# A change to a kernel

A Trainium2 kernel in Tile for eight cores. Each change is traced through the code before it is run; then its result is given, and at the end why.

## The inputs

From the reference program:

~~~python
kernel_name = 'mk_seq_postln_d2_jaxref_r8_812db2'
~~~

The reference program's inputs, by name, type and shape, before any split over the cores:

~~~text
L0_attn_x: bfloat16 [4, 512, 512]
L0_attn_wq: bfloat16 [512, 4096]
L0_attn_wk: bfloat16 [512, 1024]
L0_attn_wv: bfloat16 [512, 1024]
L0_attn_wo: bfloat16 [4096, 512]
L0_ffn_w12: bfloat16 [1024, 512]
L0_ffn_b12: bfloat16 [1024]
L0_ffn_w3: bfloat16 [512, 512]
L0_ffn_b3: bfloat16 [512]
L1_attn_w_attn: bfloat16 [512, 1536]
L1_attn_b_attn: bfloat16 [1536]
L1_attn_w_proj: bfloat16 [512, 512]
L1_attn_b_proj: bfloat16 [512]
L1_ffn_w12: bfloat16 [1024, 512]
L1_ffn_b12: bfloat16 [1024]
L1_ffn_w3: bfloat16 [512, 512]
L1_ffn_b3: bfloat16 [512]
~~~

## The kernel

This version passes the check below.

~~~python
import math
import ml_dtypes
import numpy as np
import concourse.bass as bass
import concourse.tile as tile
from concourse import mybir
from concourse.libnrt import (
    TRN2_NUM_CORES_PER_NODE,
    PhysicalAddress,
    get_dma_mask_from_physical,
    logical_to_physical_core_id,
)
BF = mybir.dt.bfloat16
F32 = mybir.dt.float32
ACTF = mybir.ActivationFunctionType
OP = mybir.AluOpType
PE, ACT, DVE, POOL, SP = (
    mybir.EngineType.PE,
    mybir.EngineType.Activation,
    mybir.EngineType.DVE,
    mybir.EngineType.Pool,
    mybir.EngineType.SP,
)
EPS = 1e-5
C8 = ("core_a", "core_b", "hbm")
def input_shard_spec():
    spec = {"L0_attn_x": (("core_a", "core_b"), None, None), "L0_attn_wo": ("hbm", None)}
    for n in "qkv":
        spec[f"L0_attn_w{n}"] = (None, "hbm")
    for l in range(2):
        spec[f"L{l}_ffn_w12"] = (C8, None)
        spec[f"L{l}_ffn_w3"] = (C8, None)
    return spec
def _consts():
    half = 64
    inv = 10000.0 ** (-np.arange(half, dtype=np.float64) / half)
    pos = np.arange(512, dtype=np.float64)
    ang = pos[None, :] * inv[:, None]
    cos = np.tile(np.cos(ang), (2, 1))
    sin = np.tile(np.sin(ang), (2, 1))
    i = np.arange(128)
    low = (i[:, None] <= i[None, :]).astype(np.float64)
    upp = (i[:, None] > i[None, :]).astype(np.float64)
    slopes = (2.0 ** (-0.25)) ** np.arange(1, 33, dtype=np.float64)
    def wtab(delta):
        return np.exp(slopes[None, :] * (i[:, None] + delta - 64.0))
    bf, fp = [], []
    off = {}
    for par in range(2):
        sg = np.concatenate([sin[:64], -sin[64:]], 0)
        parts = [
            ("ident", np.eye(128)), ("cos", cos), ("sin", sg),
            ("low", low), ("upp", upp),
            ("w0", wtab(0)), ("w3", wtab(-384 if par == 0 else -128)),
            ("w4", wtab(-256)), ("w5F", wtab(-128) * par), ("w5L", wtab(-128) * (1 - par)),
        ]
        o = 0
        for n, a in parts:
            off[n] = (o, a.shape[1])
            o += a.shape[1]
        bf.append(np.concatenate([a for _, a in parts], 1))
        vm = np.zeros((128, 4))
        for v in range(4):
            vm[:, v] = ((i % 64) // 16 == v) / 16.0
        fparts = [("vm", vm), ("sa", np.full((128, 1), 1.0 - par)), ("sb", np.full((128, 1), float(par))),
                  ("mhalf", np.full((128, 1), -0.5))]
        o = 0
        for n, a in fparts:
            off[n] = (o, a.shape[1])
            o += a.shape[1]
        fp.append(np.concatenate([a for _, a in fparts], 1))
    ex = []
    for par in range(2):
        blocks = (0, 1, 2, 3) if par == 0 else (1, 0, None, 2)
        tabs = []
        for qb in ((0, 3) if par == 0 else (1, 2)):
            for kb in blocks:
                rel = (i[None, :] - i[:, None] + ((kb or 0) - qb) * 128).astype(np.float64)
                tabs.append(np.where((rel <= 0) & (kb is not None), rel, -1e30))
        tabs.append(np.tile(slopes[None, :], (128, 1)))
        tabs.append((i[:, None] // 16 == np.arange(8)[None, :]).astype(np.float64))
        ex.append(np.concatenate(tabs, 1))
    off["ex"] = np.stack(ex).astype(np.float32)
    return (np.stack(bf).astype(np.float32).astype(ml_dtypes.bfloat16),
            np.stack(fp).astype(np.float32), off)
def kernel(tc: tile.TileContext, ins: dict, outs: list) -> None:
    nc = tc.nc
    out = outs[0]
    cbf, cfp, off = _consts()
    cbf_d = nc.inline_tensor(cbf, name="cbf")
    cfp_d = nc.inline_tensor(cfp, name="cfp")
    NB, NF = cbf.shape[2], cfp.shape[2]
    cex_d = nc.inline_tensor(off["ex"], name="cex")
    pid = nc.partition_id()
    par = pid % 2
    from contextlib import ExitStack
    with ExitStack() as ctx:
        sb = ctx.enter_context(tc.tile_pool(name="sb", bufs=1))
        wk2 = ctx.enter_context(tc.tile_pool(name="wk2", bufs=2))
        class Banks:
            def __init__(self, *pools):
                self.pools, self.n = list(pools), 0
            def tile(self, shape, dtype, name="b"):
                self.n += 1
                return self.pools[self.n % len(self.pools)].tile(shape, dtype, name=name)
        pso = Banks(ctx.enter_context(tc.tile_pool(name="pso", bufs=1, space=bass.MemoryType.PSUM)))
        class Turns:
            def __init__(self, pool, **banks):
                self.pool, self.banks, self.n = pool, banks, {}
            def tile(self, shape, dtype, name):
                n = self.n[name] = (self.n.get(name, -1) + 1) % self.banks[name]
                return self.pool.tile(shape, dtype, name=f"{name}{n}")
        ps_cm = tc.tile_pool(name="ps", bufs=1, space=bass.MemoryType.PSUM)
        ps = Turns(ps_cm.__enter__(), pj=2, s=2, po=3)
        l0w = ctx.enter_context(tc.tile_pool(name="l0w", bufs=1))
        l0_cm = tc.tile_pool(name="l0", bufs=1)
        l0 = Turns(l0_cm.__enter__(), rq=2, ru=2, rw_=2, pt0_=3, pt1_=3, an=2)
        l0a_cm = tc.tile_pool(name="l0a", bufs=1)
        l0a = l0a_cm.__enter__()
        x = ins["L0_attn_x"]
        xs = l0a.tile([128, 4, 512], BF, name="xs")
        cb = sb.tile([128, NB], BF, name="cb")
        cf = sb.tile([128, NF], F32, name="cf")
        def cst(n):
            o, w = off[n]
            return (cf if n in ("vm", "sa", "sb", "mhalf") else cb)[:, o:o + w]
        c1 = off["cos"][0]
        junk = sb.tile([128, 512], BF, name="junk")
        nc.vector.memset(junk[:], 0.0)
        early = sb.tile([128, 1], F32, name="early")
        c2 = off["low"][0]
        wk = l0a.tile([128, 4, 512], BF, name="wk")
        wv = l0a.tile([128, 4, 512], BF, name="wv")
        wq = [l0a.tile([128, 4, 512], BF, name=f"wq{g}") for g in range(4)]
        wo = l0w.tile([128, 16, 512], BF, name="wo")
        nc.scalar.dma_start(out=cb[:, 0:c1], in_=cbf_d[0, :, 0:c1])
        nc.scalar.activation(early[:], junk[:, 0:1], ACTF.Exp)
        for j in range(2):
            nc.sync.dma_start(out=xs[:, 2 * j:2 * j + 2, :],
                                              in_=x[0, j * 256:(j + 1) * 256, :].rearrange("(a i) c -> i a c", a=2))
        def halves(dst, src, eng, i):
            eng.dma_start(out=dst[:, :, i * 256:(i + 1) * 256], in_=src[:, i * 256:(i + 1) * 256].rearrange("(k i) c -> i k c", i=128))
        halves(wk, ins["L0_attn_wk"], nc.sync, 0)
        halves(wq[0], ins["L0_attn_wq"], nc.sync, 0)
        nc.sync.dma_start(out=cb[:, c1:c2], in_=cbf_d[0, :, c1:c2])
        halves(wq[0], ins["L0_attn_wq"], nc.sync, 1)
        nc.sync.dma_start(out=wv[:], in_=ins["L0_attn_wv"].rearrange("(k i) c -> i k c", i=128))
        halves(wk, ins["L0_attn_wk"], nc.sync, 1)
        nc.sync.dma_start(out=cb[:, c2:NB], in_=cbf_d[bass.ds(par, 1), :, c2:NB].rearrange("a p n -> (a p) n"))
        nc.sync.dma_start(out=cf[:], in_=cfp_d[bass.ds(par, 1), :, :].rearrange("a p n -> (a p) n"))
        for g in range(1, 4):
            nc.sync.dma_start(out=wq[g][:], in_=ins["L0_attn_wq"][:, g * 512:(g + 1) * 512].rearrange("(k i) c -> i k c", i=128))
        xo = sb.tile([128, 2, 512], BF, name="xo")
        for i in range(2):
            nc.sync.dma_start(out=xo[:, i, :], in_=x[0, bass.ds((256 + par * 128) if i else 128 - par * 128, 128), :])
        ident = cst("ident")
        wn = l0a.tile([128, 2, 2, 512], BF, name="wn")
        for l in range(2):
            nc.sync.dma_start(out=wn[:, l, 0, :], in_=ins[f"L{l}_ffn_w12"][:, :])
            nc.sync.dma_start(out=wn[0:64, l, 1, :], in_=ins[f"L{l}_ffn_w3"][:, :])
        nc.sync.dma_start(out=wo[:], in_=ins["L0_attn_wo"].rearrange("(h d) c -> d h c", d=128))
        brow = sb.tile([128, 3, 512], BF, name="brow")
        nc.gpsimd.memset(brow[:], 0.0)
        bb = sb.tile([128, 3, 512], BF, name="bb")
        b2c = sb.tile([128, 2, 4], BF, name="b2c")
        b2f = sb.tile([128, 2, 4], F32, name="b2f")
        onesrow = sb.tile([128, 128], BF, name="onesrow")
        nc.gpsimd.memset(onesrow[:], 1.0)
        wap = sb.tile([128, 4, 2048], BF, name="wap")
        bqk = sb.tile([128, 4], BF, name="bqk")
        bqkf = sb.tile([128, 4], F32, name="bqkf")
        for l in range(2):
            nc.sync.dma_start(out=brow[0:1, l, :], in_=ins[f"L{l}_ffn_b12"][None, 0:512])
            nc.sync.dma_start(out=bb[:, 2 * l, :], in_=ins[f"L{l}_ffn_b3"][None, :].to_broadcast((128, 512)))
            with nc.allow_non_contiguous_dma(reason="bias columns"):
                nc.sync.dma_start(out=b2c[:, l, :], in_=ins[f"L{l}_ffn_b12"][512:1024].rearrange("(t i) -> i t", i=128))
        nc.sync.dma_start(out=wap[:, :, 0:1536], in_=ins["L1_attn_w_attn"].rearrange("(k i) c -> i k c", i=128))
        with nc.allow_non_contiguous_dma(reason="bias columns"):
            nc.sync.dma_start(out=bqk[:], in_=ins["L1_attn_b_attn"][0:512].rearrange("(t i) -> i t", i=128))
        nc.sync.dma_start(out=brow[0:1, 2, :], in_=ins["L1_attn_b_attn"][1024:1536][None, :])
        nc.sync.dma_start(out=bb[:, 1, :], in_=ins["L1_attn_b_proj"][None, :].to_broadcast((128, 512)))
        nc.sync.dma_start(out=wap[:, :, 1536:2048], in_=ins["L1_attn_w_proj"].rearrange("(k i) c -> i k c", i=128))
        nc.gpsimd.tensor_copy(bqkf[:], bqk[:])
        nc.gpsimd.tensor_copy(b2f[:], b2c[:])
        x1 = sb.tile([128, 2, 512], BF, name="x1")
        x2 = sb.tile([128, 2, 512], BF, name="x2")
        x3 = sb.tile([128, 2, 512], BF, name="x3")
        x4 = sb.tile([128, 2, 512], BF, name="x4")
        wsh = sb.tile([128, 2, 768], BF, name="wsh")
        wall = sb.tile([128, 8, 1536], BF, name="wall")
        def mm(o, a, b, start, stop, **kw):
            return nc.tensor.matmul(o, a, b, start=start, stop=stop, **kw)
        def ln_sums(psum, halves):
            st = wk2.tile([128, 2, 6], F32, name="lnst")
            n = 512 // halves
            for i in range(halves):
                nc.vector.bn_stats(st[:, i, :], psum[:, i * n:(i + 1) * n])
            return psum, st, halves
        def ln_stats(psum, halves=1, sums=None, neg=False):
            psum, st, halves = sums or ln_sums(psum, halves)
            mv = wk2.tile([128, 2], F32, name="lnmv")
            rs = wk2.tile([128, 1], F32, name="lnrs")
            nc.vector.bn_aggr(mv[:], st[:, 0:halves, :].rearrange("p a s -> p (a s)"))
            nc.vector.tensor_scalar(mv[:, 1:2], mv[:, 1:2], EPS, None, op0=OP.add)
            nc.gpsimd.tensor_tensor(rs[:], mv[:, 1:2], cst("mhalf"), op=OP.pow)
            if neg:
                nm = wk2.tile([128, 1], F32, name="lnnm")
                nc.vector.tensor_scalar(nm[:], mv[:, 0:1], -1.0, None, op0=OP.mult)
                return psum, nm, rs
            return psum, mv, rs
        def ln_apply(h, dst):
            psum, mv, rs = h
            nc.vector.tensor_scalar(dst, psum, mv[:, 0:1], rs[:], op0=OP.subtract, op1=OP.mult)
        def ln_apply_act(h, dst):
            psum, nm, rs = h
            sh = wk2.tile([128, 1], F32, name="lnsh")
            nc.gpsimd.tensor_tensor(sh[:], nm[:], rs[:], op=OP.mult)
            nc.scalar.activation(dst, psum, ACTF.Identity, scale=rs[:], bias=sh[:])
        def ok_count(oks, n, pool=None, name="o"):
            cnt = (pool or pso).tile([128, n], F32, name=name)
            for i, ok in enumerate(oks):
                mm(cnt[0:1, :], onesrow[:, 0:1], ok, i == 0, i == len(oks) - 1)
            return cnt, 128.0 * len(oks)
        def all_ok(count):
            cnt, full = count
            n = cnt.shape[1]
            each = wk2.tile([1, n], F32, name="each")
            total = wk2.tile([1, 1], F32, name="total")
            bad = wk2.tile([1, 1], mybir.dt.int32, name="bad")
            nc.scalar.activation(each[:], cnt[0:1, :], ACTF.Copy, accum_out=total[:])
            nc.scalar.activation(bad[:], total[:], ACTF.Copy, scale=-1.0, bias=full * n)
            return bad
        NODE = TRN2_NUM_CORES_PER_NODE
        def phys(node4):
            return [logical_to_physical_core_id(lg, node4, trn_type="TRN2") for lg in range(NODE)]
        same = phys(0) == phys(1)
        def arms(engines):
            for arm in tc.SwitchCoreId(engines, n=NODE if same else 4 * NODE):
                table = phys(arm.node_id_4 & 1)
                me = arm.pa.phys
                lg = table.index(me)
                yield lg % 8, me, table[lg - lg % 8:lg - lg % 8 + 8]
        def pair_exchange(pieces, outs_):
            with tc.collective(replica_groups=[list(range(8))], shared_outs=outs_, sems=1, alternate_barrier_sems=True) as cc:
                for r, me, chip in arms([POOL]):
                    to = chip[r ^ 1]
                    mask = get_dma_mask_from_physical(me, to)
                    assert bin(mask).count("1") == 16, hex(mask)
                    pa = PhysicalAddress.from_phys(to)
                    cc.remote_dma_fused([bass.RemoteDMATransfer(dma_engine_mask=mask, pieces=[
                        ([a], [bass.Dst(d, rid=pa.rid, pnc=pa.pnc, write_sem=cc.sems[0].sem)]) for a, d in pieces(r)])])
                cc.wait_inc(cc.sems[0], 16, acquire=outs_)
        part = sb.tile([128, 2, 512], BF, name="part")
        rx = sb.tile([128, 2, 512], BF, name="rx")
        xT = l0a.tile([128, 4, 512], BF, name="xT")
        def warm(dst, n, cols=512):
            for _ in range(n):
                mm(dst[:, 0:cols], junk[:, 0:128], junk[:, 0:cols], True, True)
        with tc.manual_schedule(engines={PE, ACT, DVE}):
            warm(pso.tile([128, 512], F32, name="o"), 6)
            for j in range(4):
                tp = ps.tile([128, 4, 128], BF, name="pj" if j % 2 == 0 else "s")
                for k in range(4):
                    nc.tensor.transpose(tp[:, k, :], xs[:, j, k * 128:(k + 1) * 128], ident)
                nc.vector.tensor_copy(xT[:, :, j * 128:(j + 1) * 128], tp[:])
        v1 = l0w.tile([128, 4, 4, 129], BF, name="v1")
        nc.gpsimd.memset(v1[:, :, :, 128], 1.0)
        at = l0w.tile([128, 4, 4, 4, 128], BF, name="at")
        kr = l0w.tile([128, 4, 512], BF, name="kr")
        qr = l0w.tile([128, 4, 4, 512], BF, name="qr")
        def rope(ps_, dst, pool):
            c, s = cst("cos"), cst("sin")
            qb_ = l0.tile([128, 512], BF, name="rq")
            u = l0.tile([128, 512], BF, name="ru")
            w = l0.tile([128, 512], BF, name="rw_")
            nc.scalar.copy(qb_[:], ps_)
            nc.vector.tensor_tensor(u[:], qb_[:], c, op=OP.mult)
            nc.vector.tensor_tensor(w[64:128], qb_[0:64], s[0:64], op=OP.mult)
            nc.vector.tensor_tensor(w[0:64], qb_[64:128], s[64:128], op=OP.mult)
            (nc.gpsimd if pool else nc.vector).tensor_tensor(dst, u[:], w[:], op=OP.add)
        def proj_k(g):
            pk = ps.tile([128, 512], F32, name="pj")
            n = 256 if g == 0 else 512
            for i in range(0, 512, n):
                for k in range(4):
                    mm(pk[:, i:i + n], wk[:, k, g * 128:(g + 1) * 128], xT[:, k, i:i + n], k == 0, k == 3)
            rope(pk[:], kr[:, g, :], g > 0)
        def proj_q(g, hi):
            pq = ps.tile([128, 512], F32, name="pj")
            for k in range(4):
                mm(pq[:], wq[g][:, k, hi * 128:(hi + 1) * 128], xT[:, k, :], k == 0, k == 3)
            rope(pq[:], qr[:, g, hi, :], hi < 3 if g == 0 else hi == 1)
        def proj_v(j):
            pvv = ps.tile([128, 512], F32, name="pj")
            for k in range(4):
                mm(pvv[:], xT[:, k, j * 128:(j + 1) * 128], wv[:, k, :], k == 0, k == 3)
            nc.scalar.copy(v1[:, j, :, 0:128], pvv[:].rearrange("i (v d) -> i v d", v=4))
        def share(l):
            tp = ps.tile([128, 768], BF, name="pj")
            for k in range(4):
                nc.tensor.transpose(tp[:, k * 128:(k + 1) * 128], wn[:, l, 0, k * 128:(k + 1) * 128], ident)
            for k in range(4):
                nc.tensor.transpose(tp[:, 512 + k * 64:512 + (k + 1) * 64], wn[0:64, l, 1, k * 128:(k + 1) * 128], ident[0:64, 0:64])
            nc.vector.tensor_copy(wsh[:, l, 0:512], tp[:, 0:512])
            nc.vector.tensor_scalar(wsh[:, l, 512:768], tp[:, 512:768], 0.5, None, op0=OP.mult)
        def gather_ffn():
            with tc.collective(replica_groups=[list(range(8))], shared_outs=[wall[:]], sems=1, alternate_barrier_sems=True) as cc:
                inc = cc.remote_dma_broadcast_einops(wall[:], wsh[:].rearrange("p l c -> p (l c)"),
                                                     remote_sem=cc.sems[0], repeat="R p f -> S p R f")
                cc.wait_inc(cc.sems[0], inc, acquire=[wall[:]])
        ptd, and_ = {}, {}
        rcs = sb.tile([128, 4, 4, 4], F32, name="rcs")
        def scores(g, b):
            for i, j in enumerate([b] if b == 0 else [b, b - 1]):
                s = ps.tile([128, 4, 128], F32, name="s")
                mm(s[:], kr[:, g, j * 128:(j + 1) * 128], qr[:, g, :, b * 128:(b + 1) * 128], True, True)
                pt = l0.tile([128, 4, 128], BF, name=f"pt{i}_")
                nc.scalar.activation(pt[:], s[:], ACTF.Exp, scale=128.0 ** -0.5)
                nc.gpsimd.affine_select(pt[:], pt[:], pattern=[[0, 4], [-1 if i else 1, 128]],
                                        compare_op=OP.is_gt if i else OP.is_ge, fill=0.0, base=0,
                                        channel_multiplier=1 if i else -1)
                ptd[g, b, j] = pt
        def pv(g, b):
            keys = [b] if b == 0 else [b, b - 1]
            an = and_[g, b] = l0.tile([128, 4, 128], BF, name="an")
            for gp in range(2):
                po = ps.tile([128, 2, 129], F32, name="po")
                for gi in range(2):
                    for i, j in enumerate(keys):
                        mm(po[:, gi, :], ptd[g, b, j][:, gp * 2 + gi, :], v1[:, j, g, :], i == 0, i == len(keys) - 1)
                rc = rcs[:, g, b, gp * 2:gp * 2 + 2]
                nc.vector.reciprocal(rc, po[:, :, 128])
                nc.vector.tensor_tensor(an[:, gp * 2:gp * 2 + 2, :], po[:, :, 0:128], rc[:, :, None].to_broadcast((128, 2, 128)), op=OP.mult)
        def att(g, b, last=False):
            tr = ps.tile([128, 4, 128], BF, name="po") if last else pso.tile([128, 4, 128], BF, name="o")
            for c in range(4):
                nc.tensor.transpose(tr[:, c, :], and_[g, b][:, c, :], ident)
            if last:
                nc.vector.tensor_copy(at[:, g, b, :, :], tr[:])
            else:
                nc.scalar.copy(at[:, g, b, :, :], tr[:])
        ORDER = (1, 0, 2, 3)
        mine = (par, 3 - par)
        theirs = (1 - par, 2 + par)
        acc = {}
        def wo_mm(own, i, lo, hi, name="pj", keep=False):
            if lo == 0:
                if not keep:
                    acc[bool(own), i] = (pso if name == "o" else ps).tile([128, 512], F32, name=name)
            blk = (mine if own else theirs)[i]
            for h in range(lo, hi):
                mm(acc[bool(own), i][:], at[:, h // 4, bass.ds(blk, 1), h % 4, :].rearrange("p a q -> p (a q)"), wo[:, h, :],
                   h == 0, h == 15 and not (own and i))
            if hi == 16 and not own:
                nc.vector.tensor_tensor(part[:, i, :], acc[bool(own), i][:], xo[:, i, :], op=OP.add)
        def l0_exact():
            with tc.tile_pool(name="fb", bufs=2) as fb:
                with tc.For_i(0, 4) as g, tc.For_i(0, 4) as h:
                    for b in range(4):
                        keys = [0] if b == 0 else [b - 1, b]
                        n = len(keys) * 128
                        s = ps.tile([128, 256], F32, name="s")
                        mm(s[:, 0:n], qr[:, bass.ds(g, 1), bass.ds(h, 1), b * 128:(b + 1) * 128].rearrange("p a c q -> p (a c q)"),
                           kr[:, bass.ds(g, 1), keys[0] * 128:keys[0] * 128 + n].rearrange("p a q -> p (a q)"), True, True)
                        sm = fb.tile([128, 256], F32, name="sm")
                        nc.vector.tensor_scalar(sm[:, 0:n], s[:, 0:n], 128.0 ** -0.5, None, op0=OP.mult)
                        if b:
                            nc.gpsimd.affine_select(sm[:, 0:128], sm[:, 0:128], pattern=[[1, 128]], compare_op=OP.is_gt,
                                                    fill=-3e38, base=0, channel_multiplier=-1)
                        nc.gpsimd.affine_select(sm[:, n - 128:n], sm[:, n - 128:n], pattern=[[-1, 128]], compare_op=OP.is_ge,
                                                fill=-3e38, base=0, channel_multiplier=1)
                        mx = fb.tile([128, 1], F32, name="mx")
                        sm_sum = fb.tile([128, 1], F32, name="sm_sum")
                        p_ = fb.tile([128, 256], BF, name="p_")
                        nc.vector.tensor_reduce(mx[:], sm[:, 0:n], mybir.AxisListType.X, OP.max)
                        nc.vector.tensor_scalar(mx[:], mx[:], -1.0, None, op0=OP.mult)
                        nc.scalar.activation(p_[:, 0:n], sm[:, 0:n], ACTF.Exp, bias=mx[:], accum_out=sm_sum[:])
                        nc.vector.reciprocal(sm_sum[:], sm_sum[:])
                        nc.vector.tensor_scalar(p_[:, 0:n], p_[:, 0:n], sm_sum[:], None, op0=OP.mult)
                        tp = ps.tile([128, 2, 128], BF, name="po")
                        pT = fb.tile([128, 2, 128], BF, name="pT")
                        for i in range(len(keys)):
                            nc.tensor.transpose(tp[:, i, :], p_[:, i * 128:(i + 1) * 128], ident)
                        nc.vector.tensor_copy(pT[:, 0:len(keys), :], tp[:, 0:len(keys), :])
                        o = ps.tile([128, 128], F32, name="s")
                        for i, j in enumerate(keys):
                            mm(o[:], v1[:, j, bass.ds(g, 1), 0:128].rearrange("p a d -> p (a d)"), pT[:, i, :], i == 0, i == len(keys) - 1)
                        nc.scalar.copy(at[:, bass.ds(g, 1), b, bass.ds(h, 1), :].rearrange("p a c q -> p (a c q)"), o[:])
                wo_mm(0, 0, 0, 16, "s")
                wo_mm(1, 0, 0, 16, keep=True)
        steps = [(g, b) for g in range(4) for b in ORDER]
        fill = {}
        for g in range(3):
            n = 4 * g
            fill[n] = [lambda g=g: proj_q(g + 1, 1)]
            fill[n + 1] = [lambda g=g: proj_q(g + 1, 2), lambda g=g: proj_q(g + 1, 3)]
            fill[n + 2] = [lambda g=g: proj_k(g + 2)] if g < 2 else []
            fill[n + 3] = [lambda g=g: proj_q(g + 2, 0)] if g < 2 else []
        fill[6] += [lambda: share(0)]
        fill[7] += [lambda: share(1), gather_ffn]
        fill[10] = [lambda: wo_mm(0, 0, 0, 4)]
        fill[11] = [lambda: wo_mm(0, 0, 4, 8)]
        fill[12] = [lambda: wo_mm(0, 0, 8, 12)]
        fill[13] = [lambda: wo_mm(1, 0, 0, 6)]
        fill[14] = [lambda: wo_mm(1, 0, 6, 9)]
        fill[15] = [lambda: wo_mm(1, 0, 9, 12)]
        with tc.manual_schedule(engines={PE, ACT, DVE}):
            proj_k(0)
            for hi in range(4):
                proj_q(0, hi)
            for j in range(2):
                proj_v(j)
            proj_k(1)
            scores(*steps[0])
            for j in range(2, 4):
                proj_v(j)
            proj_q(1, 0)
            for n, st in enumerate(steps):
                if n + 1 < 16:
                    scores(*steps[n + 1])
                pv(*st)
                for f in fill[n]:
                    f()
                if n and n < 15:
                    att(*steps[n - 1])
            ok = wk2.tile([128, 64], BF, name="ok")
            ok1 = wk2.tile([128, 64], BF, name="ok1")
            rflat = rcs[:].rearrange("p g b h -> p (g b h)")
            nc.vector.tensor_scalar(ok1[:], rflat, 1e-25, None, op0=OP.is_ge)
            nc.vector.scalar_tensor_tensor(ok[:], rflat, 1e20, ok1[:], op0=OP.is_le, op1=OP.mult)
            wo_mm(0, 0, 12, 16)
            cnt = ok_count([ok[:]], 64, ps, "s")
            att(*steps[14])
            bad = all_ok(cnt)
            att(*steps[15], last=True)
            wo_mm(1, 0, 12, 16)
        l0a_cm.__exit__(None, None, None)
        l0_cm.__exit__(None, None, None)
        l1 = ctx.enter_context(tc.tile_pool(name="l1", bufs=1, reuse_waits="tile"))
        wk3 = ctx.enter_context(tc.tile_pool(name="wk3", bufs=2, reuse_waits="tile"))
        def trans(src, name, pool, pname, act):
            tp = pool.tile([128, 4, 128], BF, name=pname)
            for k in range(4):
                nc.tensor.transpose(tp[:, k, :], src[:, k * 128:(k + 1) * 128], ident)
            d = wk3.tile([128, 4, 128], BF, name=name)
            if act:
                nc.scalar.copy(d[:], tp[:])
            else:
                nc.vector.tensor_copy(d[:], tp[:])
            return d
        def norm1(i):
            if i == 0:
                y = wk3.tile([128, 512], F32, name="y", bufs=1)
                nc.vector.tensor_tensor(y[:], acc[True, 0][:], rx[:, 0, :], op=OP.add)
            else:
                y = acc[True, i]
                mm(y[:], ident, rx[:, i, :], False, True)
            return ln_stats(y[:], neg=i == 1)
        def h_tiles(*pools):
            n = 4 // len(pools)
            return [p.tile([128, n, 128], F32, name="s" if p is pss else "h") for p in pools]
        def ffn_h(l, u, xt, hu, ms=range(4)):
            n = 4 // len(hu)
            for m in ms:
                o = hu[m // n][:, m % n, :]
                for k in range(4):
                    mm(o, wall[:, u * 4 + m, l * 768 + k * 128:l * 768 + (k + 1) * 128], xt[:, k, :], k == 0, u == 1 and k == 3)
                if u == 0:
                    mm(o, brow[:, l, m * 128:(m + 1) * 128], onesrow[:], False, True)
            return hu
        def flat(ap):
            return ap.rearrange("i t q -> i (t q)")
        def ffn_g(h0):
            return ffn_g2(ffn_th(h0), h0)
        def ffn_th(h0):
            ths = []
            for p, h in enumerate(h0):
                th = wk3.tile([128, 4 // len(h0), 128], BF, name=f"th{len(h0)}{p}", bufs=1)
                nc.scalar.activation(th[:], h[:], ACTF.Tanh, scale=0.5)
                ths.append(th)
            return ths
        def ffn_g2(ths, h0):
            n = 4 // len(ths)
            gs = []
            for p, (th, h) in enumerate(zip(ths, h0)):
                g = wk3.tile([128, n, 128], BF, name=f"g{len(ths)}{p}")
                nc.vector.scalar_tensor_tensor(g[:], th[:], 1.0, h[:], op0=OP.add, op1=OP.mult)
                gs += [g[:, i, :] for i in range(n)]
            return gs
        def ffn_x4(l, g, h1, x4T=None, ms=range(4)):
            if x4T is None:
                x4T = wk3.tile([128, 4, 128], BF, name="x4T")
            n = 4 // len(h1)
            for m in ms:
                nc.vector.scalar_tensor_tensor(x4T[:, m, :], h1[m // n][:, m % n, :], b2f[:, l, m:m + 1], g[m], op0=OP.add, op1=OP.mult)
            return x4T
        xr = l1.tile([128, 2, 2, 512], BF, name="xr")
        def biased(n, i, xin):
            nc.gpsimd.tensor_tensor(xr[:, n % 2, i, :], xin, bb[:, n, :], op=OP.add)
        def residual(n, i, pool=None, name="o"):
            o = (pool or pso).tile([128, 512], F32, name=name)
            mm(o[:], ident, xr[:, n % 2, i, :], True, False)
            return o
        def ffn_mm(l, o, x4T, ms=range(4)):
            for m in ms:
                mm(o[:], x4T[:, m, :], wall[:, :, l * 768 + 512 + m * 64:l * 768 + 512 + (m + 1) * 64], False, m == 3)
        def ffn_o(l, o, x4T, ms=range(4), neg=False):
            ffn_mm(l, o, x4T, ms)
            return ln_stats(o[:], neg=neg)
        kT = l1.tile([128, 2, 4, 128], BF, name="kT")
        vt = l1.tile([128, 2, 512], BF, name="vt")
        rk = l1.tile([128, 2, 4, 128], BF, name="rk")
        rv = l1.tile([128, 2, 512], BF, name="rv")
        qb = l1.tile([128, 2, 4, 128], BF, name="qb")
        qm = l1.tile([128, 2, 4, 4, 128], BF, name="qm")
        qX = l1.tile([128, 4, 4, 128], BF, name="qX")
        def proj_qk(u, xt, pool, name="h"):
            pp = pool.tile([128, 4, 128], F32, name=name)
            for t in range(4):
                for k in range(4):
                    mm(pp[:, t, :], wap[:, k, u * 512 + t * 128:u * 512 + (t + 1) * 128], xt[:, k, :], k == 0, k == 3)
            return pp
        def qkv_k(b, xt, pool, name="h"):
            pk = proj_qk(1, xt, pool, name)
            nc.scalar.copy(kT[:, b, :, :], pk[:])
        def qkv_v1(xt, ks, pv_=None):
            if pv_ is None:
                pv_ = PB.tile([128, 512], F32, name="o")
                mm(pv_[:], onesrow[:], brow[:, 2, :], True, False)
            for k in ks:
                mm(pv_[:], xt[:, k, :], wap[:, k, 1024:1536], False, k == 3)
            return pv_
        def qkv_v(b, xt):
            nc.scalar.copy(vt[:, b, :], qkv_v1(xt, range(4))[:])
        def qkv_q(b, xt, pool):
            pq = proj_qk(0, xt, pool)
            nc.vector.tensor_tensor(qb[:, b, :, :], pq[:], bqkf[:][:, :, None].to_broadcast((128, 4, 128)), op=OP.add)
            if b == 0:
                one_head(qm[:, b], qb[:, b])
        def one_head(dst, q):
            for v in range(4):
                nc.vector.tensor_scalar(dst[:, :, v, :], q, cst("vm")[:, v:v + 1], None, op0=OP.mult)
        def weighted(i, vsrc, wn_, eng, sel=None):
            w = l1.tile([128, 32, 18], BF, name=f"vw{i}")
            wc = cst(wn_)
            if sel:
                nc.gpsimd.tensor_copy(w[:, :, 17], cst(sel).to_broadcast((128, 32)))
            else:
                nc.gpsimd.memset(w[:, :, 17], 1.0)
            nc.gpsimd.tensor_copy(w[:, :, 16], wc)
            eng.tensor_tensor(w[:, :, 0:16], vsrc.rearrange("i (h d) -> i h d", d=16),
                              wc[:, :, None].to_broadcast((128, 32, 16)), op=OP.mult)
            return w
        def l1_scores(t, q, ksrc, name="pt"):
            s = pss.tile([128, 2, 4, 128], F32, name="s")
            for r in range(2):
                mm(s[:, r, :, :], ksrc[r * 64:(r + 1) * 64, t, :], q[r * 64:(r + 1) * 64], True, True)
            pt = wk3.tile([128, 2, 4, 128], BF, name=name, bufs=4)
            nc.scalar.activation(pt[:], s[:], ACTF.Exp)
            return pt
        def mask_half(pt):
            nc.vector.tensor_tensor(pt[:, 0], pt[:, 0], cst("low")[:, None, :].to_broadcast((128, 4, 128)), op=OP.mult)
            nc.gpsimd.affine_select(pt[:, 1], pt[:, 1], pattern=[[0, 4], [1, 128]], compare_op=OP.is_ge, fill=0.0, base=0, channel_multiplier=-1)
        def mask_all(pt):
            for r in range(2):
                nc.vector.tensor_tensor(pt[:, r], pt[:, r], cst("low")[:, None, :].to_broadcast((128, 4, 128)), op=OP.mult)
        def new_av(pool):
            return pool.tile([128, 512], F32, name="o")
        def heads(av):
            return av[:, 0:144].rearrange("i (h d) -> i h d", d=18)
        def idle(av, n):
            mm(av[:, 144:144 + n], junk[:, 0:128], junk[:, 0:n], False, True, skip_group_check=True)
        def l1_pv(av, t, pt, vw, first, last):
            for hh in range(8):
                mm(heads(av)[:, hh, :], pt[:, hh // 4, hh % 4, :], vw[:, t * 8 + hh, :], first and hh == 0, last, skip_group_check=True)
        ao = l1.tile([128, 2, 512], BF, name="ao")
        rw = l1.tile([128, 2, 4, 8], F32, name="rw")
        us = l1.tile([128, 2, 4, 8], F32, name="us")
        def finish(b, t, av):
            o = heads(av)
            nc.vector.reciprocal(rw[:, b, t], o[:, :, 16])
            nc.vector.tensor_copy(us[:, b, t], o[:, :, 17])
            nc.vector.tensor_tensor(ao[:, b, t * 128:(t + 1) * 128].rearrange("i (h d) -> i h d", d=16),
                                    o[:, :, 0:16], rw[:, b, t][:, :, None].to_broadcast((128, 8, 16)), op=OP.mult)
        def l1_exact():
            with tc.tile_pool(name="fb", bufs=1) as fb:
                cx = fb.tile([128, 1064], F32, name="cx")
                nc.sync.dma_start(out=cx[:], in_=cex_d[bass.ds(par, 1), :, :].rearrange("a p n -> (a p) n"))
                ks = (kT[:, 0], rk[:, 0], rk[:, 1], kT[:, 1])
                vs = (vt[:, 0], rv[:, 0], rv[:, 1], vt[:, 1])
                with tc.For_i(0, 4) as t, tc.For_i(0, 8) as hh, tc.For_i(0, 2) as b:
                    qh = fb.tile([128, 128], BF, name="qh")
                    nc.vector.tensor_scalar(qh[:], qb[:, bass.ds(b, 1), bass.ds(t, 1), :].rearrange("p a c q -> p (a c q)"),
                                            cx[:, bass.ds(hh + 1056, 1)], None, op0=OP.mult)
                    s = pss.tile([128, 4, 128], F32, name="s")
                    for j in range(4):
                        mm(s[:, j, :], qh[:], ks[j][:, bass.ds(t, 1), :].rearrange("p a q -> p (a q)"), True, True)
                    sm = fb.tile([128, 512], F32, name="sm")
                    nc.vector.tensor_scalar(sm[:], cx[:, bass.ds(b * 512, 512)], cx[:, bass.ds(t * 8 + hh + 1024, 1)], None, op0=OP.mult)
                    nc.vector.scalar_tensor_tensor(sm[:], flat(s[:]), 1.0 / 16, sm[:], op0=OP.mult, op1=OP.add)
                    mx = fb.tile([128, 1], F32, name="mx")
                    tot = fb.tile([128, 1], F32, name="tot")
                    p_ = fb.tile([128, 512], BF, name="p_")
                    nc.vector.tensor_reduce(mx[:], sm[:], mybir.AxisListType.X, OP.max)
                    nc.vector.tensor_scalar(mx[:], mx[:], -1.0, None, op0=OP.mult)
                    nc.scalar.activation(p_[:], sm[:], ACTF.Exp, bias=mx[:], accum_out=tot[:])
                    nc.vector.reciprocal(tot[:], tot[:])
                    nc.vector.tensor_scalar(p_[:], p_[:], tot[:], None, op0=OP.mult)
                    pT = trans(p_, "aT", pss, "s", False)
                    o = PA.tile([128, 16], F32, name="o")
                    for j in range(4):
                        mm(o[:], pT[:, j, :], vs[j][:, bass.ds(t * 128 + hh * 16, 16)], j == 0, j == 3)
                    nc.vector.tensor_copy(ao[:, bass.ds(b, 1), bass.ds(t * 128 + hh * 16, 16)].rearrange("p a d -> p (a d)"), o[:])
                with tc.For_i(0, 2) as b:
                    def row(ap):
                        return ap[:, bass.ds(b, 1), :].rearrange("p a c -> p (a c)")
                    aT = trans(row(ao), "aT", pss, "s", False)
                    o = PA.tile([128, 512], F32, name="o")
                    mm(o[:], ident, xr[:, 1, bass.ds(b, 1), :].rearrange("p a c -> p (a c)"), True, False)
                    ln_apply(proj(o, aT), row(x3))
                for i in range(2):
                    biased(2, i, x3[:, i, :])
                xt = trans(x3[:, 0, :], "xt", pss, "s", False)
                h0, h1 = [pss.tile([128, 4, 128], F32, name="s") for _ in range(2)]
                with tc.For_i(0, 4) as m:
                    for u, hu in enumerate((h0, h1)):
                        hm = hu[:, bass.ds(m, 1), :].rearrange("p a q -> p (a q)")
                        for k in range(4):
                            mm(hm, wall[:, bass.ds(m + u * 4, 1), 768 + k * 128:896 + k * 128].rearrange("p a c -> p (a c)"), xt[:, k, :], k == 0, u == 1 and k == 3)
                        if u == 0:
                            mm(hm, brow[:, 1, bass.ds(m * 128, 128)], onesrow[:], False, True)
                ffn_x4(1, ffn_g([h0]), [h1], x4T)
                mm(st["o"][:], ident, x3[:, 0, :], False, True)
                c_o(range(3))
        st = {}
        x4T = l1.tile([128, 4, 128], BF, name="x4F")
        def c_o(ms):
            if 0 in ms:
                mm(st["o"][:], ident, xr[:, 0, 0, :], True, False)
            ffn_mm(1, st["o"], x4T, ms)
        def proj_res(i, o):
            mm(o[:], ident, xr[:, 1, i, :], True, False)
        def proj_mm(o, aT, ks):
            for k in ks:
                mm(o[:], aT[:, k, :], wap[:, k, 1536:2048], False, k == 3)
        def proj(o, aT):
            proj_mm(o, aT, range(4))
            return ln_stats(o[:])
        with tc.If(nc.values_load(bad[:], min_val=0, max_val=24576) > 0):
            l0_exact()
        pair_exchange(lambda r: [(part[:, 0, :], rx[:, 0, :])], [rx[:, 0]])
        with tc.manual_schedule(engines={PE, ACT, DVE}):
            wo_mm(0, 1, 0, 16)
        pair_exchange(lambda r: [(part[:, 1, :], rx[:, 1, :])], [rx[:, 1]])
        every = [wo[:, 0:8, :], wap[:].rearrange("p k c -> p (k c)")[:, 0:4096].rearrange("p (r c) -> p r c", r=8)]
        def gather(cc, b):
            near = [(range(1, 4), slice(0, 512), cc.sems[b])]
            if b == 0:
                far = [(range(4, 8), slice(0, 512), cc.sems[2])]
            else:
                far = [(range(4, 8), slice(i * 256, i * 256 + 256), cc.sems[3 + i]) for i in range(2)]
            for r, me, chip in arms([POOL, SP] if b == 0 else [POOL, SP, ACT]):
                if r == 0:
                    second = nc.scalar if b else nc.sync
                    ov = out.rearrange("q (k p) c -> p q k c", p=128)
                    ev = every[b][:].rearrange("p (q s) c -> p q s c", s=2)
                    k0, k1 = (0, 3)[b], (1, 2)[b]
                    nc.sync.dma_start(out=ov[:, 0, k0, :], in_=x4[:, b, :])
                    if b == 0:
                        cc.wait_entry_barrier(synchronizes=[e[:] for e in every])
                    for ranks, cs, sem in near + far:
                        n = sum(bin(get_dma_mask_from_physical(chip[q], me)).count("1") for q in ranks)
                        cc.wait_inc(sem, n, acquire=[every[b][:, ranks[0]:ranks[-1] + 1, cs]])
                        q0, q1 = ranks[0] // 2, ranks[-1] // 2 + 1
                        second.dma_start(out=ov[:, q0:q1, k1, cs], in_=ev[:, q0:q1, 1, cs])
                        q0 = (ranks[0] + 1) // 2
                        nc.sync.dma_start(out=ov[:, q0:q1, k0, cs], in_=ev[:, q0:q1, 0, cs])
                else:
                    pa = PhysicalAddress.from_phys(chip[0])
                    for ranks, cs, sem in near + far:
                        if r in ranks:
                            cc.remote_dma_fused([bass.RemoteDMATransfer(
                                dma_engine_mask=get_dma_mask_from_physical(me, chip[0]), src=x4[:, b, cs],
                                dst=bass.Dst(every[b][:, r, cs], rid=pa.rid, pnc=pa.pnc, write_sem=sem.sem))])
        with tc.manual_schedule(engines={PE, ACT, DVE}):
            wo_mm(1, 1, 0, 4, "o")
            lnF = norm1(0)
            ln_apply(lnF, x1[:, 0, :])
            biased(0, 0, x1[:, 0, :])
            xtF = trans(x1[:, 0, :], "xt", ps, "s", True)
            wo_mm(1, 1, 4, 16)
            lnL = norm1(1)
        ps_cm.__exit__(None, None, None)
        pss = ctx.enter_context(tc.tile_pool(name="pss", bufs=2, space=bass.MemoryType.PSUM, reuse_waits="tile"))
        pso.pools.append(ctx.enter_context(tc.tile_pool(name="pso2", bufs=1, space=bass.MemoryType.PSUM, reuse_waits="tile")))
        psh = Banks(*(ctx.enter_context(tc.tile_pool(name=f"psh{i}", bufs=1, space=bass.MemoryType.PSUM, reuse_waits="tile")) for i in range(2)))
        PA, PB = pso.pools
        HA, HB = psh.pools
        with tc.manual_schedule(engines={PE, ACT, DVE}):
            h0 = ffn_h(0, 0, xtF, h_tiles(HA, pss))
            th = ffn_th(h0)
            ln_apply_act(lnL, x1[:, 1, :])
            biased(0, 1, x1[:, 1, :])
            gF = ffn_g2(th, h0)
            h1 = ffn_h(0, 1, xtF, h_tiles(HB, pss))
            x4F = ffn_x4(0, gF, h1)
            o = residual(0, 0, PB)
            xtL = trans(x1[:, 1, :], "xt", PA, "o", True)
            lnF = ffn_o(0, o, x4F, range(4), True)
            h0 = ffn_h(0, 0, xtL, h_tiles(HA, pss))
            th = ffn_th(h0)
            ln_apply_act(lnF, x2[:, 0, :])
            biased(1, 0, x2[:, 0, :])
            gL = ffn_g2(th, h0)
            h1 = ffn_h(0, 1, xtL, h_tiles(HB, pss))
            o = residual(0, 1, PA)
            x4L = ffn_x4(0, gL, h1)
            xtF = trans(x2[:, 0, :], "xt2", PB, "o", True)
            lnL = ffn_o(0, o, x4L, range(4), True)
            qkv_k(0, xtF, HA)
            qkv_q(0, xtF, HB)
            ln_apply_act(lnL, x2[:, 1, :])
            biased(1, 1, x2[:, 1, :])
            v = qkv_v1(xtF, (0, 1))
            xtL = trans(x2[:, 1, :], "xt2", PA, "o", True)
            qkv_v1(xtF, (2, 3), v)
            nc.scalar.copy(vt[:, 0, :], v[:])
        pair_exchange(lambda r: [(flat(kT[:, 0, :, :]), flat(rk[:, 0, :, :])), (vt[:, 0, :], rv[:, 0, :])], [rk[:, 0], rv[:, 0]])
        with tc.manual_schedule(engines={PE, ACT, DVE}):
            oF = HA.tile([128, 512], F32, name="h")
            proj_res(0, oF)
            pts = [l1_scores(t, qm[:, 0, t], kT[:, 0]) for t in (0, 1)]
            qkv_k(1, xtL, PA, "o")
        pair_exchange(lambda r: [(flat(kT[:, r % 2, :, :]), flat(rk[:, 1, :, :]))], [rk[:, 1]])
        with tc.manual_schedule(engines={PE, ACT, DVE}):
            vwF = weighted(0, vt[:, 0, :], "w0", nc.gpsimd)
            vw2 = weighted(2, vt[:, 0, :], "w3", nc.gpsimd)
            vw3 = weighted(3, rv[:, 0, :], "w4", nc.gpsimd)
            qkv_q(1, xtL, HB)
            pts.append(l1_scores(2, qm[:, 0, 2], kT[:, 0]))
            qkv_v(1, xtL)
        pair_exchange(lambda r: [(vt[:, r % 2, :], rv[:, 1, :])], [rv[:, 1]])
        with tc.manual_schedule(engines={PE, ACT, DVE, POOL}):
            pts.append(l1_scores(3, qm[:, 0, 3], kT[:, 0]))
            one_head(qX, qb[:, bass.ds(1 - par, 1), :].rearrange("p a t q -> p (a t) q"))
            vwXF = weighted(4, rv[:, 1, :], "w5F", nc.vector, "sb")
            for pt in pts:
                mask_half(pt)
            one_head(qm[:, 1], qb[:, 1])
            oL = HB.tile([128, 512], F32, name="h")
            proj_res(1, oL)
            warm(PA.tile([128, 512], F32, name="o"), 1)
            vwXL = weighted(5, rv[:, 1, :], "w5L", nc.gpsimd, "sa")
            vwL = weighted(1, vt[:, 1, :], "w0", nc.gpsimd)
            jobs = [("X", t) for t in range(4)] + [(n, t) for t in range(4) for n in (1, 2, 3)]
            avs, pt = {}, {}
            st["o"], st["oL"] = oF, oL
            def sc(k):
                kind, t = jobs[k]
                if kind == "X":
                    pt[k] = l1_scores(t, qX[:, t], rk[:, 1], "ptx")
                else:
                    pt[k] = l1_scores(t, qm[:, 1, t], {1: kT[:, 1], 2: kT[:, 0], 3: rk[:, 0]}[kind])
            def pv_x(t):
                avs[t] = new_av(PB if t == 3 else PA)
                l1_pv(avs[t], t, pt[t], vwXL, True, False)
            def pv(k):
                kind, t = jobs[k]
                if kind == "X":
                    av = new_av((PA, PB)[t % 2])
                    l1_pv(av, t, pts[t], vwF, True, False)
                    l1_pv(av, t, pt[k], vwXF, False, True)
                    idle(av, 192)
                    finish(0, t, av)
                    return
                l1_pv(avs[t], t, pt[k], {1: vwL, 2: vw2, 3: vw3}[kind], False, kind == 1)
                if kind == 1:
                    if t == 1:
                        idle(avs[t], 368)
                    finish(1, t, avs[t])
            def f_trans():
                st["aT"] = trans(ao[:, 0, :], "aT", PB, "o", False)
            def f_proj(ks):
                proj_mm(st["o"], st["aT"], ks)
            def f_ln():
                st["ln"] = ln_stats(st["o"][:])
            def f_x3():
                ln_apply(st["ln"], x3[:, 0, :])
                biased(2, 0, x3[:, 0, :])
            def f_trans2():
                st["xt"] = trans(x3[:, 0, :], "xt", PB, "o", False)
            def f_h(u, ms):
                if ("h", u) not in st:
                    st["h", u] = h_tiles(pss, pss) if u else h_tiles(HA)
                ffn_h(1, u, st["xt"], st["h", u], ms)
            def l_trans(ks):
                n = len(ks)
                tp = PA.tile([128, 4, 128], BF, name="o")
                for k in ks:
                    nc.tensor.transpose(tp[:, k, :], ao[:, 1, k * 128:(k + 1) * 128], ident)
                aT = wk3.tile([128, n, 128], BF, name=f"aL{n}", bufs=1)
                nc.vector.tensor_copy(aT[:], tp[:, ks[0]:ks[0] + n, :])
                return {k: aT[:, i, :] for i, k in enumerate(ks)}
            def l_proj(ks):
                for k in ks:
                    mm(oL[:], st["aL"][k], wap[:, k, 1536:2048], False, k == 3)
            extra = {4: [f_trans], 5: [lambda: f_proj((0, 1))], 6: [lambda: f_proj((2, 3)), f_ln, f_x3],
                     9: [f_trans2], 10: [lambda: f_h(0, (0, 1))], 13: [lambda: st.update(aL=l_trans((0, 1, 2)))],
                     14: [lambda: f_h(0, (2, 3)), lambda: st.update(th=ffn_th(st["h", 0]))],
                     15: [lambda: l_proj((0, 1, 2))]}
            masks = {4: [4], 5: [7], 10: [10], 12: [13]}
            sc(0)
            sc(1)
            warm(PB.tile([128, 512], F32, name="o"), 3)
            for k, (kind, t) in enumerate(jobs):
                if k + 2 < 16:
                    sc(k + 2)
                if kind == 1 and t < 3:
                    pv_x(t)
                elif kind == 2 and t == 3:
                    pv_x(t)
                if kind == 3:
                    pv(k)
                    pv(k - 2)
                elif kind != 1:
                    pv(k)
                for f in extra.get(k, []):
                    f()
                for j in masks.get(k, ()):
                    mask_all(pt[j])
                if k in (7, 8):
                    idle(avs[t], 368)
            rflat, uflat = [a[:].rearrange("i b t h -> i (b t h)") for a in (rw, us)]
            ok = [wk2.tile([128, 64], BF, name=f"ok{i}") for i in range(3)]
            nc.gpsimd.tensor_scalar(ok[0][:], rflat, 1e-30, None, op0=OP.is_ge)
            nc.gpsimd.tensor_scalar(ok[1][:], rflat, 1e28, None, op0=OP.is_le)
            nc.gpsimd.tensor_scalar(ok[2][:], uflat, 1e4, None, op0=OP.is_le)
            st["aL"] = l_trans((3,))
            st["g"] = ffn_g2(st["th"], st["h", 0])
            f_h(1, (0,))
            l_proj((3,))
            lnL = ln_stats(oL[:], neg=True)
            f_h(1, (1, 2, 3))
            cnt = ok_count([a[:] for a in ok], 64, PA)
            bad = all_ok(cnt)
            ffn_x4(1, st["g"], st["h", 1], x4T, range(3))
            st["o"] = PB.tile([128, 512], F32, name="o")
            c_o(range(3))
            ln_apply_act(lnL, x3[:, 1, :])
            ffn_x4(1, st["g"], st["h", 1], x4T, (3,))
            biased(2, 1, x3[:, 1, :])
        with tc.If(nc.values_load(bad[:], min_val=0, max_val=24576) > 0):
            l1_exact()
        with tc.manual_schedule(engines={PE, ACT, DVE}):
            xt = trans(x3[:, 1, :], "xt", PA, "o", False)
            c_o((3,))
            h0 = ffn_h(1, 0, xt, h_tiles(HA, HB))
            lnF = ln_stats(st["o"][:], neg=True)
            g = ffn_g(h0)
            ln_apply_act(lnF, x4[:, 0, :])
        with tc.collective(replica_groups=[list(range(8))], shared_outs=[e[:] for e in every], sems=5, alternate_barrier_sems=True) as cc:
            gather(cc, 0)
            with tc.manual_schedule(engines={PE, ACT, DVE}):
                h1 = ffn_h(1, 1, xt, h_tiles(pss, pss))
                x4L = ffn_x4(1, g, h1)
                o = residual(2, 1, PA)
                ln_apply(ffn_o(1, o, x4L), x4[:, 1, :])
            gather(cc, 1)
~~~

## The check

Each version is built for the chip and then run in the instruction-level simulator with its race detector on. The run must end, and the outputs must be finite and agree with the reference within bounds. A version can fail by a data race, a semaphore race, a deadlock, NaN or inf, wrong values, a read of memory that it has not written, or a refusal by the build. The simulator fills memory that was never written with NaN and refuses most reads of bytes that still belong to an earlier tile. Tile gives a tile its slot at its first write; tiles of one tag take their slots in the order in which the code first writes them, while other ready work may be reordered; a deadlock over slots is found when the kernel is built.

## Change 1, to the kernel above

~~~diff
--- before.py
+++ after.py
@@ -507,6 +507,7 @@
         def ffn_o(l, o, x4T, ms=range(4), neg=False):
             ffn_mm(l, o, x4T, ms)
             return ln_stats(o[:], neg=neg)
+        st = {}
         kT = l1.tile([128, 2, 4, 128], BF, name="kT")
         vt = l1.tile([128, 2, 512], BF, name="vt")
         rk = l1.tile([128, 2, 4, 128], BF, name="rk")
@@ -522,7 +523,7 @@
             return pp
         def qkv_k(b, xt, pool, name="h"):
             pk = proj_qk(1, xt, pool, name)
-            nc.scalar.copy(kT[:, b, :, :], pk[:])
+            (nc.vector.tensor_copy if b else nc.scalar.copy)(kT[:, b, :, :], pk[:])
         def qkv_v1(xt, ks, pv_=None):
             if pv_ is None:
                 pv_ = PB.tile([128, 512], F32, name="o")
@@ -531,7 +532,7 @@
                 mm(pv_[:], xt[:, k, :], wap[:, k, 1024:1536], False, k == 3)
             return pv_
         def qkv_v(b, xt):
-            nc.scalar.copy(vt[:, b, :], qkv_v1(xt, range(4))[:])
+            nc.vector.tensor_copy(vt[:, b, :], qkv_v1(xt, range(4))[:])
         def qkv_q(b, xt, pool):
             pq = proj_qk(0, xt, pool)
             nc.vector.tensor_tensor(qb[:, b, :, :], pq[:], bqkf[:][:, :, None].to_broadcast((128, 4, 128)), op=OP.add)
@@ -551,11 +552,12 @@
             eng.tensor_tensor(w[:, :, 0:16], vsrc.rearrange("i (h d) -> i h d", d=16),
                               wc[:, :, None].to_broadcast((128, 32, 16)), op=OP.mult)
             return w
-        def l1_scores(t, q, ksrc, name="pt"):
+        def l1_scores(t, q, ksrc, name="pt", slots=6):
             s = pss.tile([128, 2, 4, 128], F32, name="s")
             for r in range(2):
                 mm(s[:, r, :, :], ksrc[r * 64:(r + 1) * 64, t, :], q[r * 64:(r + 1) * 64], True, True)
-            pt = wk3.tile([128, 2, 4, 128], BF, name=name, bufs=4)
+            st[name] = (st.get(name, -1) + 1) % slots
+            pt = wk3.tile([128, 2, 4, 128], BF, name=f"{name}{st[name]}", bufs=1)
             nc.scalar.activation(pt[:], s[:], ACTF.Exp)
             return pt
         def mask_half(pt):
@@ -632,7 +634,6 @@
                 ffn_x4(1, ffn_g([h0]), [h1], x4T)
                 mm(st["o"][:], ident, x3[:, 0, :], False, True)
                 c_o(range(3))
-        st = {}
         x4T = l1.tile([128, 4, 128], BF, name="x4F")
         def c_o(ms):
             if 0 in ms:
@@ -737,12 +738,11 @@
             vw2 = weighted(2, vt[:, 0, :], "w3", nc.gpsimd)
             vw3 = weighted(3, rv[:, 0, :], "w4", nc.gpsimd)
             qkv_q(1, xtL, HB)
-            pts.append(l1_scores(2, qm[:, 0, 2], kT[:, 0]))
+            pts += [l1_scores(t, qm[:, 0, t], kT[:, 0]) for t in (2, 3)]
+            one_head(qX, qb[:, bass.ds(1 - par, 1), :].rearrange("p a t q -> p (a t) q"))
             qkv_v(1, xtL)
         pair_exchange(lambda r: [(vt[:, r % 2, :], rv[:, 1, :])], [rv[:, 1]])
         with tc.manual_schedule(engines={PE, ACT, DVE, POOL}):
-            pts.append(l1_scores(3, qm[:, 0, 3], kT[:, 0]))
-            one_head(qX, qb[:, bass.ds(1 - par, 1), :].rearrange("p a t q -> p (a t) q"))
             vwXF = weighted(4, rv[:, 1, :], "w5F", nc.vector, "sb")
             for pt in pts:
                 mask_half(pt)
@@ -758,7 +758,7 @@
             def sc(k):
                 kind, t = jobs[k]
                 if kind == "X":
-                    pt[k] = l1_scores(t, qX[:, t], rk[:, 1], "ptx")
+                    pt[k] = l1_scores(t, qX[:, t], rk[:, 1], "ptx", 4)
                 else:
                     pt[k] = l1_scores(t, qm[:, 1, t], {1: kT[:, 1], 2: kT[:, 0], 3: rk[:, 0]}[kind])
             def pv_x(t):
@@ -811,9 +811,11 @@
             masks = {4: [4], 5: [7], 10: [10], 12: [13]}
             sc(0)
             sc(1)
-            warm(PB.tile([128, 512], F32, name="o"), 3)
+            warm(PB.tile([128, 512], F32, name="o"), 2)
+            sc(2)
+            sc(3)
             for k, (kind, t) in enumerate(jobs):
-                if k + 2 < 16:
+                if 1 < k < 14:
                     sc(k + 2)
                 if kind == 1 and t < 3:
                     pv_x(t)
~~~

### Trace

1. The diff, hunk by hunk.
 a. `st = {}` moves up to just after `ffn_o`; the later one is removed.
 b. `qkv_k` copies PSUM to `kT[:, b]` on VectorE when `b` is 1, and on ScalarE when it is 0.
 c. `qkv_v` copies to `vt[:, b]` on VectorE.
 d. `l1_scores` takes `slots`, counts in `st[name]`, and uses tags `pt0..pt5` and `ptx0..ptx3` with `bufs=1`. Before, tags `pt` and `ptx` had four slots each.
 e. `pts` 2 and 3 and `one_head(qX, ...)` are issued before `qkv_v(1, xtL)` and the last `pair_exchange`.
 f. The warm-up on PB goes from 3 matmuls to 2. `sc(2)` and `sc(3)` move ahead of the loop, whose guard becomes `1 < k < 14`.

2. Names. The loop `for n, st in enumerate(steps)` binds the same kernel-level `st` to a tuple. Could `l1_scores` find a tuple? That loop runs before the l1 functions are defined, `st = {}` rebinds afterwards, and nothing rebinds it again (`st` in `ln_sums` is local). The keys `"pt"` and `"ptx"` meet none of `"o"`, `"oL"`, `"aT"`, `"ln"`, `"xt"`, `("h", u)`, `"th"`, `"aL"`, `"g"`. Tags `pt0` and so on are new in `wk3`; `pt0_` belongs to `l0`. The name is sound.

3. Loop coverage. `sc(0)` to `sc(3)` come before the loop. k=0 and k=1 issue none, k=2 issues `sc(4)`, k=7 issues `sc(9)`, k=13 issues `sc(15)`, and k=14 and 15 issue none. Sixteen calls, each once, and each `pt[k]` exists before `pv(k)`.

4. Slots of `pt`. `pts[0..3]` take pt0..pt3. `pt[4]` takes pt4 and `pt[5]` takes pt5.
 - `pt[6]` takes pt0 at k=4; `pts[0]` is last read by `pv(0)` at k=0.
 - `pt[7]`, `pt[8]` and `pt[9]` take pt1, pt2 and pt3 at k=5, 6, 7; the old readers were at k=1, 2, 3.
 - `pt[10]` takes pt4 at k=8. Is `pt[4]` still wanted? It is kind 1 and is consumed by `pv(k - 2)` at k=6, so no.
 - `pt[11]` takes pt5 at k=9; `pt[5]` was read at k=5.
 - `pt[12]` takes pt0 at k=10 (`pt[6]` read at k=6). `pt[13]` takes pt1 at k=11 (`pt[7]` read at k=9, through `pv(9)` then `pv(7)`).
 - `pt[14]` takes pt2 at k=12 and `pt[15]` takes pt3 at k=13; the readers were at k=8 and k=9.
 Each old reader is issued before the new writer, so no slot cycle forms. `ptx0..3` are used once each. The masks at k=4, 5, 10 and 12 touch `pt[4]`, `pt[7]`, `pt[10]` and `pt[13]`, all written by then.

5. PSUM for the moved scores. A score tile is 2×4×128×4 = 4096 B, two banks, and `pss` has two slots. Can `sc(2)` and `sc(3)` block PE before `pv(0)`? `sc(2)` needs the slot of `sc(0)`, freed by that tile's Exp on ScalarE. That Exp writes a fresh `ptx0` and needs nothing PE issues later. `sc(3)` follows Exp 1 likewise. The same holds for `pts` 2 and 3, which wait on the Exps of `pts` 0 and 1. The warm tile on PB has no reader and is released by its last matmul; `pv(1)` then takes PB. No wait points forward.

6. The moved `one_head(qX, qb[:, bass.ds(1 - par, 1), :])`. It may read either half of `qb`. `qkv_q(0, ...)` wrote `qb[:, 0]` two blocks earlier, and `qkv_q(1, xtL, HB)` now stands a few lines above, on the same VectorE order. Same-engine order alone does not make a read after write safe, as the Trainium skill's VectorE page warns, but Tile emits the wait from the tracked access. The first reader of `qX` is `sc(0)`, later. `qm[:, 0]` and `kT[:, 0]` for `pts` 3 were written earlier too.

7. Engine moves. VectorE may read fp32 PSUM and write bf16 SBUF, so both copies are legal. `pk` sits in PA and `pv_` in PB; one input each. Consumers of `kT[:, 1]` are the second exchange and the kind 1 scores; of `vt[:, 1]`, the last exchange and `vwL`. All are issued after the copies, so the dependency moves with the writer. VectorE order in that block is the `qb` add, four `qX` products, then the `vt` copy; none waits on the exchange which that copy feeds. The exchange's receive buffer `rv[:, 1]` is first read by `weighted(4, ...)`, after it. Semaphores and barrier counts are untouched.

8. SBUF growth: ten 2048 B slots instead of eight, 4096 B more. Sum per partition, small tiles rounded to 32 B:
 - `sb`: 69376 (chiefly `wall` 24576, `wap` 16384, `x1..x4` 8192).
 - `wk2`: 1024 × 2 = 2048.
 - `l0w`: 16384 + 4128 + 16384 + 4096 + 16384 = 57376.
 - `l1`: `xr` 4096, five 2048 tiles, `qm` 8192, `qX` 4096, six `vw` 6912, `ao` 2048, `rw` and `us` 512, `x4F` 1024: 37120.
 - `wk3`: `xt`, `xt2`, `x4T`, `aT` 8192; `y` 2048; `th` 2048; `g` 4096; `aL` 1024; pt tiles 20480: 37888.
 Sum: 203808. `l1_exact` adds `fb`: 4256 + 256 + 2048 + 64 + 1024 = 7648, giving 211456 B.

9. Does that fit? About 208 KiB is usable on trn2, so about 1,400 B remain. `l0_exact`'s own `fb` is 2 × 2112 = 4224, smaller. The earlier phase has `l0` and `l0a` at 14336 + 36864 = 51200 in place of 75008. It fits on this count, with a thin margin; any builder reservation beyond the carveout is not shown.

10. Values. Apart from one warm-up matmul that has no reader, the same products, masks and sums run on the same operands; the engine of two copies, the issue order and the tags of the probability tiles change. The guard counts `rw` and `us` are unchanged.

11. Weighing. No race, cycle or unwritten read follows from the lines. The riskiest new access is the rewrite of pt4 by `sc(10)` at k=8, closed by `pv(k - 2)` at k=6. The remaining doubt is the roughly 1,400 B of SBUF headroom, which would show as a build refusal. The forecast is a pass.

Verdict before the run: it passes the check (chance of passing: 85 in 100).

### Result

The version passed the check.

## Why change 1 passed

A near version deadlocked:

~~~text
concourse.bass_interp.DeadlockException: Deadlock detected!
Tile pt6_4464 (needed by I-4465, InstActivation from kernel.py::561) is waiting for a slot of tag 'pt6' (without tag= or offset=, a tile's tag is its name) of pool 'wk3' (bufs=1); all of that tag's slots are held by pt6_4270.
Tile s_4507 (needed by I-4508, InstMatmult from kernel.py::192) is waiting for a slot of tag 's' (without tag= or offset=, a tile's tag is its name) of pool 'pss' (bufs=2); all of that tag's slots are held by s_4461, s_4475.
If the tiles on a line above must be live at the same time, raise bufs= for their tag or give some of them another tag.
[cut]
~~~

From that version to this one:

~~~diff
--- before.py
+++ after.py
@@ -553,10 +553,10 @@
                               wc[:, :, None].to_broadcast((128, 32, 16)), op=OP.mult)
             return w
-        def l1_scores(t, q, ksrc):
+        def l1_scores(t, q, ksrc, name="pt", slots=6):
             s = pss.tile([128, 2, 4, 128], F32, name="s")
             for r in range(2):
                 mm(s[:, r, :, :], ksrc[r * 64:(r + 1) * 64, t, :], q[r * 64:(r + 1) * 64], True, True)
-            st["n"] = (st.get("n", -1) + 1) % 8
-            pt = wk3.tile([128, 2, 4, 128], BF, name=f"pt{st['n']}", bufs=1)
+            st[name] = (st.get(name, -1) + 1) % slots
+            pt = wk3.tile([128, 2, 4, 128], BF, name=f"{name}{st[name]}", bufs=1)
             nc.scalar.activation(pt[:], s[:], ACTF.Exp)
             return pt
@@ -759,5 +759,5 @@
                 kind, t = jobs[k]
                 if kind == "X":
-                    pt[k] = l1_scores(t, qX[:, t], rk[:, 1])
+                    pt[k] = l1_scores(t, qX[:, t], rk[:, 1], "ptx", 4)
                 else:
                     pt[k] = l1_scores(t, qm[:, 1, t], {1: kT[:, 1], 2: kT[:, 0], 3: rk[:, 0]}[kind])
~~~

The most fragile place is the lifetime of the X probability tiles. `pt[2]` is read by `pv(2)` at k=2 and again by `pv_x(2)`, which runs only at k=10.

In the near version one counter modulo 8 served every tile. `pts` took pt0 to pt3, the X tiles pt4 to pt7, and the later jobs pt0 onward, so `sc(10)`, issued at k=8, wanted pt6. That is pt6_4464, with pt6_4270 being `pt[2]`: of the twenty `l1_scores` calls, only those of `sc(2)` and `sc(10)` get pt6. The Exp of `sc(10)` then waits for `pv_x(2)`. `sc(10)` and `sc(11)` hold both slots of `s`, s_4461 and s_4475. `sc(12)` at k=10 needs a third, s_4507, and stands before `pv_x(2)` in the PE order of `manual_schedule`. That closes the cycle.

The passing line is `l1_scores(t, qX[:, t], rk[:, 1], "ptx", 4)`. Four X tiles meet four slots, so none is rewritten, however late `pv_x` reads. The remaining sixteen tiles, four of `pts` and twelve later jobs, rotate over six slots. The tightest reuse is two trips: pt4 is rewritten by `sc(10)` at k=8 after `pv(4)` at k=6, and pt1 by `sc(13)` at k=11 after `pv(7)` at k=9.

The deciding rule, from the message and the code: a slot's last reader must not stand, in a fixed engine order, behind work that waits for that slot, directly or through another slot which that wait keeps held.

On a chip. No chip run of this version is shown, and a pass in the simulator leaves that open.

The trace in hindsight. The forecast was right. Step 4 decided it: its table of trips recounts correctly, and "`ptx0..3` are used once each" is the reason the near version's cycle cannot form. That step never mentions the second read in `pv_x`, which is why the separate tag is needed, but its closure holds without it. The space sum of 203808 B, and 211456 B with the `fb` pool of `l1_exact`, recounts. No step's conclusion is false, but step 7's list of consumers is incomplete: `l1_exact` also reads `kT[:, 1]` and `vt[:, 1]`, likewise after the copies. The pass settles the doubt of step 9 about the roughly 1,400 B of headroom: the build accepted the kernel.

To carry over. When tiles of different lifetimes are given rotating tags in a fixed engine order, list each tile's last reader, including a late second one such as `pv_x`, and check that it is issued before the rewrite of its slot and before any work stalled by that rewrite.
